# A change to a kernel

A Trainium2 kernel in raw Bass. Each change is traced through the code before it is run; then its result is given, and at the end why.

## The inputs

From the reference program:

~~~python
kernel_name = 'mk_decoder_preln_d1_seqx_r4_7b4e37'
~~~

The reference program's inputs, by name, type and shape:

~~~text
x: float32 [2, 512, 1024]
ctx_4096: float32 [2, 1024, 1024]
L0_attn_Wq: float32 [1024, 4096]
L0_attn_Wk: float32 [1024, 1024]
L0_attn_Wv: float32 [1024, 1024]
L0_attn_Wo: float32 [4096, 1024]
L0_xattn_x1_scale: float32 [1]
L0_xattn_x1_zp: float32 [1]
L0_xattn_x2_scale: float32 [1]
L0_xattn_x2_zp: float32 [1]
L0_ffn_A_w: float32 [512, 1024]
L0_ffn_B_w: float32 [1024, 512]
L0_ffn_Wq_w: float32 [16, 1024]
L0_ffn_keys: float32 [64, 16]
~~~

## The kernel

This version passes the check below. Parts that the changes do not touch are left out, as marked.

~~~python
from contextlib import ExitStack
import numpy as np
import concourse.bass as bass
from concourse import mybir
BACC = {"dynamic_dma_scratch_size": 2048}
P = 128
ALU = mybir.AluOpType
ACT = mybir.ActivationFunctionType
F32 = mybir.dt.float32
F32R = mybir.dt.float32r
BF16 = mybir.dt.bfloat16
HEAD = 128
# ... lines 13 to 32 left out
SUMS = {"S1": 1, "S3": 2, "S2": 3, "S4": 4}
# ... lines 34 to 49 left out
UNITS = 64
HALVES = 16
SEQ = ("P1", "P6", "P2", "P7", "P5", "P4", "P3")
NARROW_HEADS = ([("q", h) for h in range(4, 16, 2)] + [("k", 4)] + [("q", h) for h in range(16, 26, 2)] + [("k", 6)]
                + [("q", h) for h in range(26, 32, 2)])
NARROW = len(NARROW_HEADS)
JOBS = 7 * NARROW
# ... lines 57 to 59 left out
JOB_UNIT = [u for u, p in PLACES[:JOBS]]
LAST_JOB_UNIT = JOB_UNIT[-1]
SHORT = [u for u in range(2, LAST_JOB_UNIT + 1) if (u, 1) not in JOB_AT]
# ... lines 63 to 65 left out
PAIRS = 8
FIRST_STEPS = 2 * PAIRS
STEP_AT = {(u, p): 2 * n + p for n, u in enumerate(range(UNITS + 1 - PAIRS, UNITS + 1)) for p in (0, 1)}
EARLY = 2 * PAIRS + PAIRS // 2
WO_PIECES = [(n, q) for n in (0, 1, 3, 2) for q in range(PAIRS)]
O_STORES = {(0, 0): ("A00", "S2", "S3", "S4"), (1, 0): ("S1",), (0, 1): ("A01",), (1, 1): ("N11",)}
def build(nc, x, ctx_in, Wq, Wk, Wv, Wo, x1s, x1z, x2s, x2z, A_w, B_w, Wr, keys, cos_in, sin_in, out):
# ... lines 73 to 80 left out
    def hold(es, mark=""):
        def sb(name, shape, dt):
            return es.enter_context(nc.sbuf_tensor(name, shape, dt))
        def sem(name):
            return es.enter_context(nc.semaphore(mark + name))
        return sb, sem
    with ExitStack() as whole:
# ... lines 88 to 100 left out
        banks = whole.enter_context(nc.psum_tensor("banks", [P, 8, 512], F32))
        qk_dram = nc.dram_tensor("qk_dram", [GROUPS * (HPG + 1), NB, P, H], F32, kind="Internal").ap()
        v_dram = nc.dram_tensor("v_dram", [NB * S, GROUPS * HEAD], F32, kind="Internal").ap()
        o_dram = {n: nc.dram_tensor(f"o_{n}", [2 * PAIRS, P, H], F32, kind="Internal").ap()
                  for n in ("A00", "A01", "N11", "S1", "S2", "S3", "S4")}
# ... lines 106 to 159 left out
        with ExitStack() as es:
# ... lines 161 to 169 left out
            shared = (resid, ident, identb, stats, moments, rstd, lnw, mean_rstd, scal, calc, scl, one, raw,
                      a_rows, b_rows, q2, ctx_pairs, q1, row_sum, banks, KT, TT, TPB, H)
# ... lines 172 to 190 left out
def quant_constants(nc, scal, calc, D, link):
    S1, Z1, S2, Z2 = (scal[:, n:n + 1] for n in range(4))
    R1, R2, Z1M, Z2M, S12, COL, ROW, BOTH, T0, T1 = (calc[:, n:n + 1] for n in range(10))
    nc.vector.reciprocal(R1, S1)
    nc.vector.reciprocal(R2, S2)
    nc.vector.tensor_scalar(Z1M, Z1, -MIDDLE, None, ALU.add)
    nc.vector.tensor_scalar(Z2M, Z2, -MIDDLE, None, ALU.add)
    link(nc.vector.tensor_tensor(S12, S1, S2, ALU.mult))
# ... lines 199 to 216 left out
def attention(nc, held, es, x_t, Wq, Wk, Wv, Wo, cos_in, sin_in, quant_in, ctx_rows, qk_dram, v_dram, o_dram,
              A_w, B_w, pair_kept, proj, heads, narrow, outp, resid, ident, identb, stats, moments, rstd, lnw, mean_rstd, scal,
              calc, scl, one, raw, a_rows, b_rows, q2, ctx_pairs, q1, row_sum, banks, KT, TT, TPB, H):
# ... lines 220 to 229 left out
    score = banks[:, 0:3, :]
    turned = banks[:, 3:5, :]
    mixed = banks[:, 5, :]
# ... lines 233 to 259 left out
    job_done, job_p1, job_read, turn_made = sem("job_done"), sem("job_p1"), sem("job_read"), sem("turn_made")
    q_kept = [sem(f"q_kept{n}") for n in range(2)]
    s_added = {n: sem(f"added_{n}") for n in ("S1", "S2", "S3", "S4")}
# ... lines 263 to 267 left out
    step_done, out_read, wt_first, wt_sum = sem("step_done"), sem("out_read"), sem("wt_first"), sem("wt_sum")
# ... lines 269 to 271 left out
    def alpha(s, fb):
        return banks[:, (6 if s in (1, 2) else 0) + fb, :]
    def beta(fb):
        return banks[:, 2 + fb, :]
    def gamma(s, fb):
        return banks[:, (6 if s == LASTP else 4) + fb, :]
# ... lines 278 to 305 left out
    def fill_bank(f):
        return banks[:, 6 + f % 2 if f in (4, 5) else 2 + f % 4 if f < 24 else 2 + f % 2, :
# ... lines 308 to 318 left out
        kind, head = NARROW_HEADS[e]
        return (Wk, head, head) if kind == "k" else (Wq, head, GROUPS + head)
    def panel_of(kind, head):
        return NARROW_HEADS.index((kind, head - head % 2))
    def turning_job(u):
        return 7 * panel_of("q", 4 * (u // 8) + u % 4) + 5 + batch_of(u) if u >= 8 else None
    def steps_of(u):
        return [STEP_AT[u, p] for p in (0, 1) if (u, p) in STEP_AT]
    def job_bank(j):
        return banks[:, 6 + j % 2, :]
# ... lines 329 to 356 left out
    def step_bank(m, t):
        return banks[:, 4 * (m % 2) + t, :]
    def step_banks(m, tp):
        return banks[:, 4 * (m % 2) + 2 * tp:4 * (m % 2) + 2 * tp + 2, :]
# ... lines 361 to 369 left out
    def _(sp):
# ... lines 371 to 415 left out
        def keep_turned(j):
# ... lines 417 to 420 left out
            sp.wait_ge(turn_made, 2 * e + b + 1)
            for n, (x, y) in enumerate(((0, 1), (1, 0))):
                rows = slice(64 * n, 64 * n + 64)
                sp.dma_start(qk_dram[head + n, b, 64 * x:64 * x + 64], made_half(b, 0)[rows, :]).then_inc(q_kept[b], 16)
                sp.dma_start(qk_dram[head + n, b, 64 * y:64 * y + 64], made_half(b, 1)[rows, :]).then_inc(q_kept[b], 16)
# ... lines 426 to 448 left out
        def load_first(f):
# ... lines 450 to 452 left out
            if f < 2:
                sp.wait_ge(job_read, 6 * NARROW - 1 + f)
# ... lines 455 to 460 left out
        def load_step(s):
# ... lines 462 to 466 left out
            name = {"P2": "A01", "P3": "S4", "P6": "S2", "P7": "S3", "P5": "S1", "P4": "N11"}[OUT[m]]
            if q == 0 and name[0] == "S":
                sp.wait_ge(s_added[name], 16 * {"S1": 3, "S2": 7, "S3": 4, "S4": 10}[name])
            elif q == PAIRS - 2 and name in ("S1", "S2", "S4"):
                sp.wait_ge(s_added[name], 16 * {"S1": 4, "S2": 8, "S4": 12}[name])
# ... lines 472 to 515 left out
        for u in range(1, UNITS):
# ... lines 517 to 519 left out
            if u == LAST_JOB_UNIT:
                load_first(0)
            if u == LAST_JOB_UNIT + 1:
# ... lines 523 to 527 left out
            if u == LAST_JOB_UNIT + 1:
# ... lines 529 to 531 left out
            for j in jobs_of(u):
                if j % 7 == 6 and j // 7 + 2 < NARROW:
                    load_narrow(j // 7 + 2)
            if u == LAST_JOB_UNIT:
                load_first(1)
            if 2 <= u <= LAST_JOB_UNIT + 1:
# ... lines 538 to 544 left out
            if u > LAST_JOB_UNIT + 1:
# ... lines 546 to 581 left out
    def _(pool):
# ... lines 583 to 589 left out
        def w_low(n):
            s, p = ORDER[n]
            pool.wait_ge(w_hi, n + 1)
            nc.gpsimd.tensor_tensor(wring[:, 1, n % 3, :], factor(s, p), as32(wring[:, 0, n % 3, :]),
                                    ALU.subtract).then_inc(w_lo, 1)
        def weight_sum(s, name):
            use = 16 * (s // 2 + 1)
            if name == "S1":
# ... lines 598 to 600 left out
            elif name == "S3":
                nc.gpsimd.tensor_tensor(quarter(s, "A10"), quarter(s, "A00"), quarter(s, "A10"),
                                        ALU.subtract).then_inc(w_sum, 1)
            elif name == "S2":
                pool.wait_ge(w_sum, 4 * s + SUMS["S3"])
                nc.gpsimd.tensor_tensor(quarter(s, "A00"), ta[:], quarter(s, "A00"), ALU.subtract).then_inc(w_sum, 1)
            else:
                pool.wait_ge(w_sum, 4 * s + SUMS["S2"])
                nc.gpsimd.tensor_tensor(quarter(s, "A01"), quarter(s, "A01"), quarter(s, "A00"),
                                        ALU.subtract).then_inc(w_sum, 1)
        def t1(t):
            pool.wait_ge(t3_sum, TPB)
            nc.gpsimd.tensor_tensor(right(t, 0), right(t, 0), left(t, 0), ALU.subtract).then_inc(t_sum, 1)
        def t4(t):
            pool.wait_ge(t_sum, 2 * TPB)
            pool.wait_ge(fill_turned, TPB + t + 1)
            nc.gpsimd.tensor_tensor(left(t, 1), left(t, 1), left(t, 0), ALU.subtract).then_inc(t_sum, 1)
        def k_low(h):
            pool.wait_ge(kv_hi, 2 * h + 1)
            nc.gpsimd.tensor_tensor(kT[1][:, h % 2, :], kv_raw[:, 0, :], as32(kT[0][:, h % 2, :]),
                                    ALU.subtract).then_inc(kv_lo, 1)
        def v_low(h):
            pool.wait_ge(kv_hi, 2 * h + 2)
            nc.gpsimd.tensor_tensor(vv[1][:, h % 2, :, :], kv_raw[:, 1, :].rearrange("p (j c) -> p j c", c=HEAD),
                                    as32(vv[0][:, h % 2, :, :]), ALU.subtract).then_inc(kv_lo, 1)
        def q_low(u):
            pool.wait_ge(q_hi, u + 1)
            nc.gpsimd.tensor_tensor(qh[1][:, u % 2, :], q_raw[:, u % 2, :], as32(qh[0][:, u % 2, :]),
                                    ALU.subtract).then_inc(q_lo, 1)
        def narrow_low(j):
            pool.wait_ge(n_hi, j + 1)
            nc.gpsimd.tensor_tensor(split(n_ring(1, j)), n_factor(j), split(as32(n_ring(0, j))), ALU.subtract
                                    ).then_inc(n_lo, 1)
            if j % 7 == 0:
                e = j // 7
                pool.wait_ge(n_lo, j + 1)
                pool.wait_ge(n_sum, 4 * e + SUMS["S3"])
                nc.gpsimd.tensor_tensor(n_quarter(e, "A00"), split(n_ta[:]), n_quarter(e, "A00"),
                                        ALU.subtract).then_inc(n_sum, 1)
        def narrow_sums(j):
            e, use = j // 7, 16 * (j // 14 + 1)
            if j % 7 == 0:
                if e:
                    pool.wait_ge(n_lo, 7 * (e - 1) + SEQ.index("P5") + 1)
# ... lines 645 to 647 left out
                nc.gpsimd.tensor_tensor(n_quarter(e, "A10"), n_quarter(e, "A00"), n_quarter(e, "A10"),
                                        ALU.subtract).then_inc(n_sum, 1)
            elif j % 7 == 6:
                pool.wait_ge(n_sum, 4 * e + SUMS["S2"])
                nc.gpsimd.tensor_tensor(n_quarter(e, "A01"), n_quarter(e, "A01"), n_quarter(e, "A00"),
                                        ALU.subtract).then_inc(n_sum, 1)
        def turn_added(j):
# ... lines 655 to 659 left out
            if b:
                nc.gpsimd.tensor_tensor(x, q_made[:, 1, :], x, ALU.subtract)
                nc.gpsimd.tensor_tensor(y, y, q_made[:, 0, :], ALU.add).then_inc(turn_made, 1)
            else:
                nc.gpsimd.tensor_tensor(x, x, q_made[:, 0, :], ALU.subtract)
                nc.gpsimd.tensor_tensor(y, q_made[:, 1, :], y, ALU.add).then_inc(turn_made, 1)
        def accumulate(name, source, g, before):
            k = 4 * (g % 4)
            if before:
                pool.wait_ge(s_added[name], 16 * before)
            nc.gpsimd.dma_start(out=o_dram[name][k:k + 4].rearrange("k p c -> (k p) c"),
                                in_=o_dram[source][k:k + 4].rearrange("k p c -> (k p) c"),
                                accum_op=ALU.add, max_dma_last_dim=8192).then_inc(s_added[name], 16)
        def accumulate_negated(g, n):
            if n == 0:
                for v in (8 * g + 6, 8 * g + 7):
                    pool.wait_ge(o_kept[v % 2], o_count(v))
            if g < 4:
                accumulate(("S2", "S3", "S4")[n], "S1", g, g)
            else:
                accumulate(("S4", "S2", "S1")[n], "N11", g, (4 + 2 * (g - 4) + 1, g, g - 4)[n])
        def accumulate_plain(g):
            for n in (8 * g + 2, 8 * g + 3):
                pool.wait_ge(o_kept[n % 2], o_count(n))
            accumulate("S4", "A01", g, 4 + 2 * (g - 4))
        def first_low(f):
            pool.wait_ge(fa_hi, f + 1)
            nc.gpsimd.tensor_tensor(oa[1][:, f % 2, :, 0:256], oraw[:, f % 2, :, 0:256],
                                    as32(oa[0][:, f % 2, :, 0:256]), ALU.subtract).then_inc(fa_lo, 1)
        pool.wait_ge(ln_out_v, 3)
        w_low(0)
        w_low(1)
        w_low(2)
        weight_sum(0, "S1")
        w_low(3)
        pool.wait_ge(ln_out_v, 5)
        weight_sum(0, "S3")
# ... lines 697 to 702 left out
        weight_sum(0, "S2")
        for n in range(5, len(ORDER)):
            s, p = ORDER[n]
            if s >= 2 and p == "P2":
                weight_sum(s, "S1")
            if s == 1 and p == "P6":
                weight_sum(s, "S1")
            if s >= 1 and p == "P6":
                weight_sum(s, "S3")
                weight_sum(s, "S2")
            if p == "P3":
                weight_sum(s, "S4")
            w_low(n)
        k_low(0)
        v_low(0)
        q_low(0)
        q_low(1)
        for j in jobs_of(1):
            narrow_sums(j)
# ... lines 722 to 727 stand in the diff
                narrow_low(j)
            for p in (1, 2):
                if (u - 1, p) in JOB_AT:
                    turn_added(JOB_AT[u - 1, p])
            for j in jobs_of(u + 1)[1:]:
                narrow_low(j)
            if u == LAST_JOB_UNIT:
# ... lines 735 to 741 stand in the diff
                    first_low(f)
            if u % 4 == 2:
                if (u, 0) in JOB_AT:
                    turn_added(JOB_AT[u, 0])
                if half_of(u) + 1 < HALVES:
                    k_low(half_of(u) + 1)
# ... lines 748 to 754 stand in the diff
        pool.wait_ge(pair_added, PAIRED // 2)
        nc.gpsimd.tensor_copy(identb, ident[:]).then_inc(ident_made, 1)
        nc.gpsimd.memset(one, 1.0).then_inc(one_made, 1)
        pool.wait_ge(step_done, 2)
        accumulate_plain(GROUPS - 1)
        accumulate_negated(GROUPS - 1, 0)
        pool.wait_ge(step_done, PAIRS + 2)
        accumulate_negated(GROUPS - 2, 1)
        pool.wait_ge(step_done, PAIRS + 5)
        accumulate_negated(GROUPS - 1, 1)
        pool.wait_ge(step_done, 2 * PAIRS + 2)
        accumulate_negated(GROUPS - 2, 2)
        pool.wait_ge(step_done, 3 * PAIRS)
        accumulate_negated(GROUPS - 1, 2)
    @block.scalar
    def _(act):
# ... lines 771 to 792 left out
        def w_high(n):
# ... lines 794 to 798 left out
            else:
                act.wait_ge(w_sum, 4 * s + SUMS[{"P6": "S2", "P7": "S3", "P5": "S1", "P3": "S4"}[p]])
# ... lines 801 to 816 left out
        def narrow_high(j):
# ... lines 818 to 821 left out
                act.wait_ge(p_done, done(LASTP, "P5", 1))
            else:
                act.wait_ge(job_done, j - 3)
            if p in ("P1", "P2", "P4"):
                act.wait_ge(n_in[e % 2][int(FACTOR[p][2])], 16 * (e // 2 + 1))
            else:
                act.wait_ge(n_sum, 4 * e + SUMS[{"P6": "S2", "P7": "S3", "P5": "S1", "P3": "S4"}[p]])
            nc.scalar.copy(split(n_ring(0, j)), n_factor(j)).then_inc(n_hi, 1)
        def keep_job(j):
            if SEQ[j % 7] == "P1":
                act.wait_ge(job_done, j + 1)
                nc.scalar.copy(n_p1[:], job_bank(j)).then_inc(job_p1, 1)
        def first_high(f):
            q = f % PAIRS
            act.wait_ge(o_in[f % 2], 16 * (f // 2 + 1))
# ... lines 837 to 843 stand in the diff
            nc.scalar.copy(oa[0][:, f % 2, :, 0:256], oraw[:, f % 2, :, 0:256]).then_inc(fa_hi, 1)
            act.wait_ge(w00_in[q // 4], 64)
            nc.scalar.copy(ob[0][:, f % 2, :, :], w00[:, 2 * q:2 * q + 2, :]).then_inc(fb_hi, 1)
        def keep_second_pass():
            act.wait_ge(first_done, FIRST_STEPS)
            for n in range(2):
                nc.scalar.copy(p1[:, 2 + n, :], banks[:, 6 + n, :]).then_inc(first_read, 1)
        def step_high(s):
            m, q = s // PAIRS, s % PAIRS
            act.wait_ge(o_in[s % 2], 16 * (FIRST_STEPS // 2 + s // 2 + 1))
            if s < 2:
                act.wait_ge(first_done, FIRST_STEPS - 1 + s)
            else:
                act.wait_ge(step_done, s - 1)
            nc.scalar.copy(oa[0][:, s % 2, :, :], oraw[:, s % 2, :, :]).then_inc(oa_hi, 1)
# ... lines 859 to 940 left out
        for u in range(UNITS):
# ... lines 942 to 948 left out
            if u == LAST_JOB_UNIT + 1:
# ... lines 950 to 962 left out
            if (u + 1, 0) in STEP_AT:
                first_high(STEP_AT[u + 1, 0])
            if (u, 0) in JOB_AT:
                keep_job(JOB_AT[u, 0])
            if (u + 1, 1) in STEP_AT and u > LAST_JOB_UNIT:
                first_high(STEP_AT[u + 1, 1])
# ... lines 969 to 990 left out
    def _(dve):
# ... lines 992 to 1005 left out
        def fill_low(f):
            dve.wait_ge(fill_hi, f + 1)
            nc.vector.tensor_tensor(fill_place(f, 1), fill_bank(f), as32(fill_place(f, 0)),
                                    ALU.subtract).then_inc(fill_lo, 1)
        def t3(t):
            dve.wait_ge(fill_turned, FILLED["P3"] - TPB + t + 1)
            nc.vector.tensor_tensor(right(t, 1), right(t, 1), right(t, 0), ALU.subtract).then_inc(t3_sum, 1)
# ... lines 1013 to 1083 left out
        def read_job(j):
# ... lines 1085 to 1104 left out
            elif p == "P4":
                if e:
                    dve.wait_ge(turn_made, 2 * e)
# ... lines 1108 to 1112 left out
            else:
                dve.wait_ge(job_read, 6 * e + 4)
                dve.wait_ge(turn_made, 2 * e + 1)
# ... lines 1116 to 1125 left out
        def probs_low(u):
            for c in range(3):
                sl = slice(chunk_at(u, c), chunk_at(u, c) + CHUNK_WIDTH[c])
                dve.wait_ge(pT_hi, 3 * u + c + 1)
                nc.vector.tensor_tensor(pT[1][:, sl], turned_chunk(turned, mixed, c), as32(pT[0][:, sl]),
                                        ALU.subtract).then_inc(pT_lo, 1)
# ... lines 1132 to 1149 left out
        def add_pair(u):
# ... lines 1151 to 1154 left out
            nc.vector.tensor_tensor(o_st[0][:, H - P:H], o_st[0][:, H - P:H], turned[:, 1, 0:P],
                                    ALU.subtract if batch_of(u) else ALU.add).then_inc(pair_added, 1)
        def first_weight_low(f):
            q = f % PAIRS
            dve.wait_ge(fb_hi, f + 1)
            nc.vector.tensor_tensor(ob[1][:, f % 2, :, :], w00[:, 2 * q:2 * q + 2, :], as32(ob[0][:, f % 2, :, :]),
                                    ALU.subtract).then_inc(fb_lo, 1)
        def keep_first_pass():
            dve.wait_ge(first_done, PAIRS)
            for n in range(2):
                nc.vector.tensor_copy(p1[:, n, :], banks[:, 6 + n, :]).then_inc(first_read, 1)
        def step_low(s):
            m, q = s // PAIRS, s % PAIRS
            dve.wait_ge(oa_hi, s + 1)
            nc.vector.tensor_tensor(oa[1][:, s % 2, :, :], oraw[:, s % 2, :, :], as32(oa[0][:, s % 2, :, :]),
                                    ALU.subtract).then_inc(oa_lo, 1)
            dve.wait_ge(ob_hi, s + 1)
            nc.vector.tensor_tensor(ob[1][:, s % 2, :, :], out_factor(m, q), as32(ob[0][:, s % 2, :, :]),
                                    ALU.subtract).then_inc(ob_lo, 1)
        def wt(m, q):
            b00, b10, b11, b01 = (w00[:, 2 * q:2 * q + 2, :], w10[:, 2 * q:2 * q + 2, :], w11[:, 2 * q:2 * q + 2, :],
                                  w01_pair(q))
            if m == 0:
                dve.wait_ge(w01_in[q // 4], 64)
                nc.vector.tensor_tensor(b01, b01, b00, ALU.subtract).then_inc(wt_first, 1)
            elif m == 1:
                dve.wait_ge(wt_first, q + 1)
                nc.vector.tensor_tensor(b11, b11, b01, ALU.subtract).then_inc(wt_sum, 1)
            elif m == 2:
                dve.wait_ge(wt_sum, q + 1)
                nc.vector.tensor_tensor(b00, b11, b00, ALU.subtract).then_inc(wt_sum, 1)
            else:
                nc.vector.tensor_tensor(b10, b10, b11, ALU.subtract).then_inc(wt_sum, 1)
        def rows(b, half, tp):
            t = TPB * b + 2 * tp
            return resid[:, t:t + 2, half * 512:half * 512 + 512]
        def p1_pair(tp):
            return p1[:, 2 * tp:2 * tp + 2, :]
        def read_banks(m):
            p = OUT[m]
            dve.wait_ge(step_done, PAIRS * (m + 1))
            for tp in range(2):
                b = step_banks(m, tp)
                if p == "P2":
                    dve.wait_ge(first_read, 4)
                    for t in (2 * tp, 2 * tp + 1):
                        dve.wait_ge(x_in[t], 32)
                    nc.vector.tensor_tensor(rows(0, 0, tp), b, rows(0, 0, tp), ALU.add).then_inc(out_read, 1)
                elif p == "P3":
                    nc.vector.tensor_tensor(rows(0, 1, tp), b, rows(0, 1, tp), ALU.add).then_inc(out_read, 1)
                elif p == "P6":
# ... lines 1206 to 1214 stand in the diff
            for tp in range(2):
                if p == "P2":
                    link(nc.vector.tensor_tensor(rows(0, 0, tp), p1_pair(tp), rows(0, 0, tp), ALU.add))
                elif p == "P6":
                    link(nc.vector.tensor_tensor(rows(0, 1, tp), p1_pair(tp), rows(0, 1, tp), ALU.add))
        def add_copy(tp, half):
            dve.wait_ge(out_read, 2 * OUT.index("P7") + 2)
            for t in (2 * tp, 2 * tp + 1):
                dve.wait_ge(x_in[TPB + t], 32)
            link(nc.vector.tensor_tensor(rows(1, half, tp), p1_pair(tp), rows(1, half, tp), ALU.add))
        def quant_ctx(n):
            dve.wait_ge(c_scaled, n + 1)
            nc.vector.tensor_scalar(raw[:, n % 2, :], raw[:, n % 2, :], 255.0, MAGIC, ALU.min, ALU.add
                                    ).then_inc(c_rounded, 1)
        def pair_ctx(q):
            dve.wait_ge(c_quant, 2 * q + 2)
            nc.vector.tensor_tensor(ctx_pairs[:, q, :], q2[:, 2 * q, :], q2[:, 2 * q + 1, :], ALU.add)
# ... lines 1232 to 1289 left out
                break
            c11(s, 0)
            c11(s, 1)
            if s in TURNED:
                c11_turn(s, 0)
                c11_turn(s, 1)
            c01(s, 0)
            c01(s, 1)
            if s == 1:
                dve.wait_ge(scal_in, 64)
                quant_constants(nc, scal, calc, D, link)
        c11(LASTP, 0)
        dve.wait_ge(mask_made, 1)
        for u in range(UNITS):
            if u > 0:
# ... lines 1305 to 1311 stand in the diff
            if u == 0:
                c11(LASTP, 1)
            if u == 1:
                c01(LASTP, 1)
            if u in SHORT:
                normalise(u)
            if (u - 1, 2) in JOB_AT:
# ... lines 1319 to 1325 stand in the diff
            if 0 < u <= PAIRED and u % 2 == 0:
                add_pair(u - 1)
            if u == 0:
                c01(LASTP, 0)
            if (u, 0) in JOB_AT:
                read_job(JOB_AT[u, 0])
            if (u, 2) in JOB_AT:
                read_job(JOB_AT[u, 1])
            if (u, 1) in STEP_AT and STEP_AT[u, 1] == PAIRS - 1:
                keep_first_pass()
            if (u + 1, 0) in STEP_AT:
                first_weight_low(STEP_AT[u + 1, 0])
        probs_low(UNITS - 1)
        first_weight_low(FIRST_STEPS - 1)
        for s in range(STEPS):
            m, q = s // PAIRS, s % PAIRS
            step_low(s)
            if 4 <= s < 4 + PAIRS:
                wt(0, s - 4)
            if 1 <= m < 4:
# ... lines 1346 to 1362 stand in the diff
        round_rows(nc, raw[:, 0, :], q1[:, 0, :], row_sum[:, 0:1], link)
    @block.tensor
    def _(pe):
        pe.wait_ge(ident_made, 1)
        def fill(f):
            p, t = FILLS[f]
            if p in ("P1", "P2"):
                pe.wait_ge(ln_out_v if SCALED[t][0] == "v" else ln_out_a, SCALED[t][1])
                src = left(t, 0 if p == "P1" else 1)
            elif p == "P3":
                pe.wait_ge(ln_out_v if SCALED[TPB + t][0] == "v" else ln_out_a, SCALED[TPB + t][1])
                src = right(t, 1)
            elif p == "P7":
                pe.wait_ge(t3_sum, t + 1)
# ... lines 1377 to 1505 left out
        def first_step(f):
# ... lines 1507 to 1509 left out
            if f == 0:
                pe.wait_ge(job_read, 6 * NARROW)
            if f == PAIRS:
                pe.wait_ge(first_read, 2)
            for k in range(2):
                for n in range(2):
                    for i, (a, c) in enumerate(PASSES):
                        ins = nc.tensor.matmul(banks[:, 6 + n, :], oa[a][:, f % 2, k, n * P:(n + 1) * P],
# ... lines 1518 to 1520 left out
        def place(u, n):
            if (u, n) in JOB_AT:
                job(JOB_AT[u, n])
            if (u, n) in STEP_AT:
                first_step(STEP_AT[u, n])
        def step(s):
# ... lines 1527 to 1535 left out
            if q == 0 and m >= 2:
                pe.wait_ge(out_read, 2 * (m - 1))
# ... lines 1538 to 1543 left out
            ins.then_inc(step_done, 1)
        for n in range(WARM):
            nc.tensor.transpose(banks[:, 7, 0:P], ident[:], ident[:])
# ... lines 1547 to 1581 left out
        pe.wait_ge(out_read, 10)
# ... lines 1583 to 1588 left out
def mix_and_experts(nc, held, es, out_t, Wr, keys, bT, resid, ident, identb, stats, moments, rstd, lnw, mean_rstd,
                    scal, calc, scl, one, raw, a_rows, b_rows, q2, ctx_pairs, q1, row_sum, banks, KT, TT, TPB, H):
# ... lines 1591 to 1605 left out
    keysT = sb("keysT", [ROUTER, EXPERTS], F32)
    v1 = raw
    q1T = sb("q1T", [P, 2, KT, P], BF16)
    part = sb("part", [P, 2, 512], F32)
    norm = sb("norm", [P, D], F32)
    xe = [sb(f"xe_{n}", [P, KT, P], F32R) for n in ("hi", "lo")]
    zg = sb("zg", [P, N], F32)
    zT = [sb(f"zT_{n}", [P, NT, P], F32R) for n in ("hi", "lo")]
    seen = sb("seen", [P, EXPERTS], F32)
    left = sb("left", [P, 2, EXPERTS], F32)
    weight = sb("weight", [P, 3, EXPERTS], F32)
    top = sb("top", [P, 2, 8], F32)
    peak = sb("peak", [P, 3], F32)
    pb = [banks[:, 0, :], banks[:, 1, :]]
    HALF = (EXPERTS + N) // 2
# ... lines 1621 to 1627 stand in the diff
    dve_link = sem("dve_link_e")
    v_scaled, v_quant, q_turned, q_copied = sem("v_scaled"), sem("v_quant"), sem("q_turned"), sem("q_copied")
    q_moved = sem("q_moved")
    f_turned, f_hi, f_lo = sem("f_turned"), sem("f_hi"), sem("f_lo")
    p_done = sem("p_done")
    sum_done, col_done = sem("sum_done"), sem("col_done")
    last_read = sem("last_read")
    row_done = sem("row_done")
    col_added = sem("col_added")
    var2, root2, scl2 = sem("var2"), sem("root2"), sem("scl2")
    m_read, m_added = sem("m_read"), sem("m_added")
    var3, root3, scale3 = sem("var3"), sem("root3"), sem("scale3")
    n_done = sem("n_done")
    mT_done, mT_hi, mT_lo = sem("mT_done"), sem("mT_hi"), sem("mT_lo")
    s_read = sem("s_read")
    z_done, z_gated = sem("z_done"), sem("z_gated")
    peak_done, exp_done = sem("peak_done"), sem("exp_done_e")
# ... lines 1645 to 1651 stand in the diff
        if i + AHEAD < TT:
            pb_order += [("mul", 2 * (i + AHEAD)), ("mul", 2 * (i + AHEAD) + 1)]
        if i == 0:
            lb_order += [("b", f) for f in range(6)]
        if i >= 1:
            lb_order += [("z", i - 1)]
            pb_order += [("out", 2 * (i - 1)), ("out", 2 * (i - 1) + 1)]
        if i == 1:
            lb_order += [("b", f) for f in range(6, 8)]
        if i + 1 < TT:
            lb_order += [("x", 2 * i + 2), ("x", 2 * i + 3)]
    lb_order += [("z", TT - 1)]
    pb_order += [("out", 2 * TT - 2), ("out", 2 * TT - 1)]
    LB = {f: n for n, f in enumerate(lb_order)}
    in_lb = [f for f in lb_order if f[0] != "z"]
    IN_LB = {f: n for n, f in enumerate(in_lb)}
    PB = {f: n for n, f in enumerate(pb_order)}
    def target(kind, f):
        if kind == "x":
            return [x[:, 4 * (f % 2):4 * (f % 2) + 4, :] for x in xe]
        if kind == "a":
            return [x[:, 4 * (f % 2):4 * (f % 2) + 4, (f // 2) * P:(f // 2 + 1) * P] for x in aT]
        if kind == "b":
# ... lines 1675 to 1681 stand in the diff
        sp.dma_start(kraw[:], keys).then_inc(k_in, 16)
        sp.dma_start(rraw[:], Wr).then_inc(r_in, 16)
        def move_turned(t):
            sp.wait_ge(v_quant, t)
            sp.wait_ge(p_done, PB["mul", 2 * (t - 2) + 1] + 1)
            if t > BY_PE:
                sp.wait_ge(q_moved, 16 * (t - BY_PE))
            sp.dma_start(q1T[:, t % 2, :, :], q1[:, t % 2, :], transpose=True).then_inc(q_moved, 16)
        move_turned(BY_PE)
        for t in range(TT - 1):
            if t + 4 < TT:
                move_turned(t + 4)
            sp.wait_ge(o_added, 2 * t + 2)
            sp.dma_start(out_t[t], resid[:, t, :]).then_inc(stored, 16)
        for half in range(2):
# ... lines 1697 to 1710 left out
    def _(act):
# ... lines 1712 to 1722 left out
        def copy_turned(t):
            act.wait_ge(q_turned, t + 1)
            if t == 2:
                act.wait_ge(p_done, PB["mul", 2 * (t - 2) + 1] + 1)
            nc.scalar.copy(q1T[:, t % 2, :, :], qb).then_inc(q_copied, 1)
        def high(kind, f):
            act.wait_ge(f_turned, LB[kind, f] + 1)
            if kind == "x" and f >= 2:
                act.wait_ge(z_done, f // 2)
            if kind == "z" and f >= 1:
                act.wait_ge(p_done, PB["out", 2 * f - 1] + 1)
            if kind == "k":
                nc.scalar.copy(keysT[:], filled(kind, f)[0:ROUTER, 0, 0:EXPERTS]).then_inc(f_hi, 1)
            else:
                nc.scalar.copy(target(kind, f)[0], filled(kind, f)).then_inc(f_hi, 1)
# ... lines 1738 to 1749 left out
        def normalise(t):
            act.wait_ge(scale3, t + 1)
            if t >= 1:
                act.wait_ge(f_turned, LB["x", 2 * t - 1] + 1)
            nc.scalar.activation(norm[:], resid[:, t, :], ACT.Identity, bias=mean_rstd[:, t:t + 1],
                                 scale=rstd[:, t:t + 1]).then_inc(n_done, 1)
        def column_term(n):
            act.wait_ge(sum_done, n + 1)
            nc.scalar.activation(colterm[:, n // 2, (n % 2) * 512:(n % 2) * 512 + 512], banks[:, n, :],
                                 ACT.Identity, bias=BOTH, scale=COL).then_inc(col_done, 1)
        def exponentials(t):
            act.wait_ge(peak_done, t + 1)
            nc.scalar.activation(weight[:, 0, :], seen[:], ACT.Exp, bias=peak[:, 0:1]).then_inc(exp_done, 1)
        def highs(kind, fills):
            for f in fills:
                high(kind, f)
        column_term(0)
        column_term(1)
        copy_turned(0)
# ... lines 1769 to 1779 stand in the diff
        high("a", 4)
        read_product(1)
        act.wait_ge(mT_done, 1)
        nc.scalar.copy(mT[0], mb.rearrange("p (k e) -> p k e", e=EXPERTS)).then_inc(mT_hi, 1)
        highs("a", range(5, 8))
        copy_turned(2)
        highs("x", range(2))
        highs("b", range(2))
        late_root(0)
        root(1)
        highs("b", range(2, 4))
        read_product(2)
        normalise(1)
        highs("b", range(4, 6))
        exponentials(0)
        highs("x", (2, 3))
        high("z", 0)
        root(2)
        normalise(2)
        highs("b", range(6, 8))
# ... lines 1800 to 1802 left out
        highs("x", (4, 5))
        read_product(4)
        root(3)
        high("z", 1)
        normalise(3)
        scale_tile(5)
        for i in range(2, TT):
# ... lines 1810 to 1815 left out
            if i > 2:
                high("z", i - 1)
# ... lines 1818 to 1822 left out
            if i + 1 < TT:
                highs("x", (2 * i + 2, 2 * i + 3))
            if i + 2 < TT:
                normalise(i + 2)
        high("z", TT - 1)
    @block.vector
    def _(dve):
# ... lines 1830 to 1852 left out
        def low(kind, f):
            dve.wait_ge(f_hi, LB[kind, f] + 1)
            if kind == "k":
                dve.wait_ge(f_lo, LB[kind, f])
                dve.sem_inc(f_lo, 1)
                return
            h, l = target(kind, f)
            nc.vector.tensor_tensor(l, filled(kind, f), h.bitcast(F32), ALU.subtract).then_inc(f_lo, 1)
# ... lines 1861 to 1879 left out
        def gate(t):
# ... lines 1881 to 1893 left out
            if t >= 1:
                dve.wait_ge(f_turned, LB["z", t - 1] + 1)
# ... lines 1896 to 1898 left out
                    zg[:, lo * RANK:hi * RANK].rearrange("p (e r) -> p e r", r=RANK),
                    bank[:, at:at + n * RANK].rearrange("p (e r) -> p e r", r=RANK),
                    weight[:, 2, lo:hi].unsqueeze(2).to_broadcast([P, n, RANK]), ALU.mult)
            ins.then_inc(z_gated, 1)
        def add_out(t, half):
            sl = slice(half * 512, half * 512 + 512)
            n = PB["out", 2 * t + half]
            dve.wait_ge(p_done, n + 1)
            nc.vector.tensor_tensor(resid[:, t, sl], pb[n % 2], resid[:, t, sl], ALU.add).then_inc(o_added, 1)
        def lows(kind, fills):
            for f in fills:
                low(kind, f)
        for n in (1, 0):
            ts = slice(TPB + 2 * n, TPB + 2 * n + 2)
# ... lines 1913 to 1927 stand in the diff
        low("a", 5)
        dve.wait_ge(mT_hi, 1)
        nc.vector.tensor_tensor(mT[1], mb.rearrange("p (k e) -> p k e", e=EXPERTS), mT[0].bitcast(F32),
                                ALU.subtract).then_inc(mT_lo, 1)
        lows("a", range(6, 8))
        lows("x", range(2))
        late_stats(TPB + 1)
        add_product(1)
        product_stats(1)
        row_term(2)
        lows("b", range(2))
        scale_of(1)
        quantise(3)
        lows("b", range(2, 4))
        add_product(2)
        lows("b", range(4, 6))
        gate(0)
        lows("x", (2, 3))
        product_stats(2)
        low("z", 0)
# ... lines 1948 to 1950 left out
        lows("b", range(6, 8))
# ... lines 1952 to 1956 left out
        lows("x", (4, 5))
# ... lines 1958 to 1962 left out
        low("z", 1)
        for i in range(2, TT):
            if 2 < i < TT - AHEAD:
                add_product(i + AHEAD)
            if i > 2:
                low("z", i - 1)
# ... lines 1969 to 1977 left out
            if i + 1 < TT:
                lows("x", (2 * i + 2, 2 * i + 3))
# ... lines 1980 to 1984 left out
        low("z", TT - 1)
        add_out(TT - 1, 0)
        add_out(TT - 1, 1)
    @block.tensor
    def _(pe):
        def pb_free(kind, f):
            n = PB[kind, f] - 2
            if n < 0:
                return
            was = pb_order[n][0]
            pe.wait_ge({"mul": m_read, "out": o_added}[was], sum(x[0] == was for x in pb_order[:n + 1]))
        def turn_fill(kind, f):
            b = filled(kind, f)
            if kind == "a" and f < 2:
                pe.wait_ge(last_read, 2)
# ... lines 2000 to 2007 stand in the diff
                blocks = [(b[:, k, :], norm[:, (4 * (f % 2) + k) * P:(4 * (f % 2) + k + 1) * P]) for k in range(4)]
            elif kind == "a":
                blocks = [(b[:, k, :], a_rows[:, f // 2, (4 * (f % 2) + k) * P:(4 * (f % 2) + k + 1) * P])
                          for k in range(4)]
            elif kind == "b":
                blocks = [(b[:, j, :], b_rows[:, f, j * P:(j + 1) * P]) for j in range(NT)]
            elif kind == "k":
                pe.wait_ge(k_in, 16)
                blocks = [(b[0:ROUTER, 0, 0:EXPERTS], kraw[:])]
            else:
                pe.wait_ge(z_gated, f + 1)
                blocks = [(b[:, j, :], zg[:, j * P:(j + 1) * P]) for j in range(NT)]
            for dst, src in blocks:
                rows = src.shape[0]
                ins = nc.tensor.transpose(dst, src, ident[0:rows, 0:rows])
            ins.then_inc(f_turned, 1)
        def turn_quantised(t):
            if t == 0:
                pe.wait_ge(last_read, 1)
            if t >= 1:
                pe.wait_ge(v_quant, t)
                pe.wait_ge(q_copied, t)
            for k in range(KT):
                ins = nc.tensor.transpose(qb[:, k, :], q1[:, t % 2, k * P:(k + 1) * P], identb[:])
            ins.then_inc(q_turned, 1)
        def multiply(t):
            if t < BY_PE:
                pe.wait_ge(q_copied, t + 1)
            else:
                pe.wait_ge(q_moved, 16 * (t - BY_PE + 1))
            if t == 0:
                pe.wait_ge(col_done, 2)
            for half in range(2):
                pb_free("mul", 2 * t + half)
                for k in range(KT):
                    ins = nc.tensor.matmul(pb[PB["mul", 2 * t + half] % 2], q1T[:, t % 2, k, :],
                                           q2[:, (t // TPB) * KT + k, half * 512:half * 512 + 512],
                                           start=(k == 0), stop=(k == KT - 1))
                ins.then_inc(p_done, 1)
        def router_matrix():
            pe.wait_ge(r_in, 16)
            pe.wait_ge(f_hi, LB["k", 0] + 1)
# ... lines 2050 to 2054 left out
        def hidden(t, ks):
            if ks[0] == 0:
                pe.wait_ge(f_lo, LB["x", 2 * t + 1] + 1)
# ... lines 2058 to 2068 left out
        def expand_last():
            t = TT - 1
            pe.wait_ge(f_hi, LB["z", t] + 1)
            for half in range(2):
# ... lines 2073 to 2078 left out
                if half == 0:
                    pe.wait_ge(f_lo, LB["z", t] + 1)
# ... lines 2081 to 2084 left out
        def expand(t, halves):
# ... lines 2086 to 2088 left out
            pe.wait_ge(f_lo, (LB["z", t] if t else LB["b", KT - 1]) + 1)
# ... lines 2090 to 2094 left out
                                               bT[c][:, j, half * 512:half * 512 + 512],
                                               start=(j == 0 and p == 0), stop=(j == NT - 1 and p == 2))
                ins.then_inc(p_done, 1)
        def turn_fills(kind, fills):
            for f in fills:
                turn_fill(kind, f)
        def column_sum(n):
            for k in range(KT // 2):
                ins = nc.tensor.matmul(banks[:, n, :], one[:],
                                       ctx_pairs[:, (n // 2) * (KT // 2) + k, (n % 2) * 512:(n % 2) * 512 + 512],
                                       start=(k == 0), stop=(k == KT // 2 - 1))
            ins.then_inc(sum_done, 1)
        column_sum(0)
        column_sum(1)
        turn_quantised(0)
# ... lines 2110 to 2119 stand in the diff
        turn_fills("a", range(5, 7))
        turn_quantised(2)
        turn_fill("a", 7)
        turn_fills("x", range(2))
        for i in range(TT):
            if i + AHEAD < TT:
                multiply(i + AHEAD)
            if i == 0:
                turn_fills("b", range(2))
            if i >= 1:
                turn_fill("z", i - 1)
            hidden(i, range(0, KT // 2))
            if i == 0:
                turn_fills("b", range(2, 4))
            if i == 1:
                turn_fills("b", range(6, 8))
            hidden(i, range(KT // 2, KT))
            if i == 0:
                turn_fills("b", range(4, 6))
            if i + 1 < TT:
                turn_fills("x", (2 * i + 2, 2 * i + 3))
# ... lines 2141 to 2144 left out
        turn_fill("z", TT - 1)
# ... lines 2146 to 2169 left out
~~~

## The check

Each version is built for the chip and then run in the instruction-level simulator with its race detector on. The run must end, and the outputs must be finite and agree with the reference within bounds. A version can fail by a data race, a semaphore race, a deadlock, NaN or inf, wrong values, a read of memory that it has not written, or a refusal by the build. The simulator fills memory that was never written with NaN and refuses most reads of bytes that still belong to an earlier tile.

## Change 1, to the kernel above

~~~diff
--- before.py
+++ after.py
@@ -722,6 +722,8 @@
         for u in range(UNITS):
             if (u - 1, 0) in JOB_AT and u - 1 < LAST_JOB_UNIT and u % 4 != 3:
                 turn_added(JOB_AT[u - 1, 0])
+            if u == LAST_JOB_UNIT + 1:
+                first_low(1)
             if u >= 1 and u + 1 < UNITS:
                 q_low(u + 1)
             for j in jobs_of(u + 1)[:1]:
@@ -735,7 +737,7 @@
                 first_low(0)
                 turn_added(JOBS - 1)
             elif u == LAST_JOB_UNIT + 1:
-                for f in range(1, 4):
+                for f in range(2, 4):
                     first_low(f)
             else:
                 for f in steps_of(u + 1):
@@ -748,7 +750,9 @@
                     v_low(half_of(u) + 1)
             for j in jobs_of(u + 2):
                 narrow_sums(j)
-            if 2 <= u % 8 <= (4 if u < 56 else 2) and u >= 8:
+            if 8 <= u < 40 and u % 8 in (4, 5, 7):
+                accumulate_negated(u // 8 - 1, (4, 5, 7).index(u % 8))
+            if 2 <= u % 8 <= (4 if u < 56 else 2) and u >= 40:
                 accumulate_negated(u // 8 - 1, u % 8 - 2)
             if u % 8 == 6 and 32 <= u < 56:
                 accumulate_plain(u // 8)
@@ -837,7 +841,6 @@
             if f == 0:
                 act.wait_ge(job_done, JOBS)
             if f == 1:
-                act.wait_ge(turn_made, 2 * NARROW)
                 act.wait_ge(q_kept[0], 64 * NARROW)
             if f >= 2:
                 act.wait_ge(first_done, f - 1)
@@ -1206,9 +1209,11 @@
                     nc.vector.tensor_tensor(p1_pair(tp), p1_pair(tp), b, ALU.subtract).then_inc(out_read, 1)
                 elif p == "P7":
                     nc.vector.tensor_tensor(p1_pair(tp), p1_pair(tp), b, ALU.add).then_inc(out_read, 1)
-                else:
-                    nc.vector.tensor_tensor(rows(1, 1, tp), rows(1, 1, tp), b, ALU.subtract)
-                    nc.vector.tensor_tensor(rows(0, 1, tp), rows(0, 1, tp), b, ALU.subtract).then_inc(out_read, 1)
+        def read_banks_twice(m, tp):
+            dve.wait_ge(step_done, PAIRS * (m + 1))
+            b = step_banks(m, tp)
+            nc.vector.tensor_tensor(rows(1, 1, tp), rows(1, 1, tp), b, ALU.subtract)
+            nc.vector.tensor_tensor(rows(0, 1, tp), rows(0, 1, tp), b, ALU.subtract).then_inc(out_read, 1)
         def add_copies(m):
             p = OUT[m]
             dve.wait_ge(out_read, 2 * m + 2)
@@ -1305,7 +1310,7 @@
                 if u == 1:
                     dve.wait_ge(st[0], 16 * (TILES - 8) // 4)
                     dve.wait_ge(st[1], 16 * (TILES - 8) // 4)
-                if (u, 1) in STEP_AT and u > LAST_JOB_UNIT + 1:
+                if u == LAST_JOB_UNIT + 3:
                     first_weight_low(STEP_AT[u, 1])
                 probs_low(u - 1)
             peaks(u)
@@ -1319,7 +1324,7 @@
                 read_job(JOB_AT[u - 1, 2])
             elif (u - 1, 1) in JOB_AT:
                 read_job(JOB_AT[u - 1, 1])
-            if u == LAST_JOB_UNIT + 1:
+            if (u, 1) in STEP_AT and u != LAST_JOB_UNIT + 3:
                 first_weight_low(STEP_AT[u, 1])
             if u not in SHORT:
                 normalise(u)
@@ -1346,17 +1351,21 @@
                 wt(m, q)
             elif m >= 4:
                 quant_ctx(s - 4 * PAIRS)
-            if m == 5 and q < PAIRS - 1:
-                pair_ctx(q)
-            if m >= 1 and q == (6 if m == 1 else 1):
+            if m == 5 and q >= 2:
+                pair_ctx(q - 2)
+            if m == 5 and 1 <= q <= 2:
+                read_banks_twice(4, q - 1)
+            if 1 <= m < 5 and q == (6 if m == 1 else 1):
                 read_banks(m - 1)
-            if m >= 1 and q == (7 if m == 1 else 2):
+            if 1 <= m < 5 and q == (7 if m == 1 else 2):
                 add_copies(m - 1)
             if m == 4 and 3 <= q < 7:
                 add_copy((q - 3) // 2, (q - 3) % 2)
             if m == 5 and 3 <= q < 3 + TPB:
                 row_stats(nc, resid, stats, moments, q - 3, link)
         row_scale_in(nc, moments, lnw, slice(0, TPB), var_ready)
+        pair_ctx(PAIRS - 2)
+        dve.wait_ge(out_read, 10)
         quant_rows(0)
         pair_ctx(PAIRS - 1)
         dve.wait_ge(c_scaled, 2 * KT + 1)
@@ -1621,7 +1630,7 @@
     EXPERTS_A = (HALF - EXPERTS) // RANK
     hb = [banks[:, 2, :], banks[:, 3, :]]
     mb = hb[0]
-    lb = [banks[:, n, :].rearrange("p (k c) -> p k c", c=P) for n in (4, 5)]
+    lb = [banks[:, n, :].rearrange("p (k c) -> p k c", c=P) for n in (4, 5, 7)]
     zb = banks[:, 6, :].rearrange("p (k c) -> p k c", c=P)
     qb = banks[:, 6, :].bitcast(BF16).rearrange("p (k c) -> p k c", c=P)
     r_in, k_in = sem("r_in"), sem("k_in")
@@ -1645,7 +1654,7 @@
     o_added, stored = sem("o_added"), sem("stored")
     Z1, S12 = scal[:, 1:2], calc[:, 4:5]
     COL, ROW, BOTH = (calc[:, n:n + 1] for n in (5, 6, 7))
-    lb_order = [("a", 0), ("a", 1), ("k", 0)] + [("a", f) for f in range(2, 8)]
+    lb_order = [("a", f) for f in range(4)] + [("k", 0)] + [("a", f) for f in range(4, 8)]
     pb_order = [("mul", m) for m in range(2 * AHEAD)]
     lb_order += [("x", 0), ("x", 1)]
     for i in range(TT):
@@ -1675,7 +1684,7 @@
             return [x[:, :, f * P:(f + 1) * P] for x in bT]
         return [x[:] for x in zT]
     def filled(kind, f):
-        return zb if kind == "z" else lb[IN_LB[kind, f] % 2]
+        return zb if kind == "z" else lb[IN_LB[kind, f] % 3]
     block = es.enter_context(nc.Block())
     @block.sync
     def _(sp):
@@ -1769,11 +1778,12 @@
         column_term(2)
         column_term(3)
         highs("a", range(2))
-        high("k", 0)
+        copy_turned(1)
+        high("a", 2)
         scale_tile(2)
         read_product(0)
-        copy_turned(1)
-        highs("a", range(2, 4))
+        high("a", 3)
+        high("k", 0)
         scale_tile(3)
         root(0)
         normalise(0)
@@ -1913,15 +1923,14 @@
             nc.vector.tensor_tensor(resid[:, ts, 0:512], resid[:, ts, 0:512], banks[:, 4 + 2 * n:6 + 2 * n, :],
                                     ALU.subtract).then_inc(last_read, 1)
         quantise(1)
-        lows("a", range(2))
-        low("k", 0)
         row_term(0)
         late_stats(TPB)
+        lows("a", range(3))
         add_product(0)
         product_stats(0)
-        low("a", 2)
+        low("a", 3)
+        low("k", 0)
         scale_of(0)
-        low("a", 3)
         row_term(1)
         quantise(2)
         low("a", 4)
@@ -2000,8 +2009,8 @@
             if kind == "z":
                 if f == 0:
                     pe.wait_ge(q_copied, BY_PE)
-            elif IN_LB[kind, f] >= 2:
-                pe.wait_ge(f_lo, LB[in_lb[IN_LB[kind, f] - 2]] + 1)
+            elif IN_LB[kind, f] >= 3:
+                pe.wait_ge(f_lo, LB[in_lb[IN_LB[kind, f] - 3]] + 1)
             if kind == "x":
                 if f % 2 == 0:
                     pe.wait_ge(n_done, f // 2 + 1)
@@ -2110,10 +2119,11 @@
         column_sum(2)
         column_sum(3)
         turn_fills("a", range(2))
+        turn_quantised(1)
+        turn_fill("a", 2)
+        multiply(0)
+        turn_fill("a", 3)
         turn_fill("k", 0)
-        multiply(0)
-        turn_quantised(1)
-        turn_fills("a", range(2, 4))
         multiply(1)
         turn_fill("a", 4)
         router_matrix()
~~~

### Trace

1. Hunks in diff order.
- Pool loop: `first_low(1)` moves to the top of unit LAST_JOB_UNIT+1; the later loop there becomes `range(2, 4)` (`fa_hi`, `fa_lo`, `oa[1]`, `oraw`).
- Pool loop: `accumulate_negated` for u in 8..39 moves from u%8 in 2,3,4 to 4,5,7 (`s_added`, `o_dram`).
- `first_high`: the wait `turn_made >= 2 * NARROW` goes for f == 1.
- `read_banks`: the last branch becomes `read_banks_twice(m, tp)` (banks 0-3 for m = 4, `resid`, `out_read`).
- DVE loop: `first_weight_low(STEP_AT[u, 1])` is early only at LAST_JOB_UNIT+3, otherwise late.
- DVE tail: `pair_ctx` is shifted by two, the read of m = 4 is split over q = 1, 2, `add_copies(4)` is dropped, and an `out_read, 10` wait is added.
- `mix_and_experts`: `lb` gets a third bank (7), `lb_order` puts `k` after `a3`, and the act, DVE and PE orders change to match, with the reuse distance at 3.

2. Unit numbers. `STEP_AT` starts at u = 57, with (57,0)=0, (57,1)=1, (58,0)=2, (59,0)=4. Pool runs `first_low(0)` at LAST_JOB_UNIT, f up to 3 at LAST_JOB_UNIT+1, and `steps_of(u + 1)` after that. For f = 4 to be next, LAST_JOB_UNIT+3 = 59, so LAST_JOB_UNIT = 56. `NARROW_HEADS` has 6+1+5+1+3 = 16 entries and JOBS = 112.

3. `first_low(1)` at u = 57 waits for `fa_hi >= 2`. The act side needs `o_in[1]`, `q_kept[0] >= 64*16` and the weights `w00_in`. The pool half of the turned data, `turn_added(JOBS - 1)`, is issued at u = 56, before this wait. The printed lines show no cycle here. The order stays f = 0, 1, 2, 3, so the counts of `fa_lo` hold.

4. Removed `turn_made` wait. Does `q_kept[0] >= 64 * NARROW` imply it? SP waits for `turn_made >= 2e + b + 1`, so the last b = 0 store implies only 31, not 32. Whether `oa[0]` slot 1 shares bytes with `q_made` or the b = 1 half lies in the omitted allocations. This stays undecided and is not used for the verdict.

5. Accumulation schedule. `accumulate_negated(g, n)` with g < 4 calls `accumulate(("S2", "S3", "S4")[n], "S1", g, g)`. Its wait is `s_added[name] >= 16 * before`, and each DMA adds 16. The new trips are:
- u = 12, 13, 15: g = 0, giving S2, S3, S4 with before = 0. Afterwards `s_added["S4"]` reaches 16.
- u = 20, 21, 23: g = 1 waits for 16. S4 reaches 32.
- u = 28, 29, 31: g = 2 waits for 32. S4 reaches 48.
- u = 36, 37, 39: g = 3 waits for 48. S4 would reach 64 only after the issue at u = 39.

6. Does any other addition to S4 stand near these? `if u % 8 == 6 and 32 <= u < 56: accumulate_plain(u // 8)` is unchanged. Its first trip is u = 38, g = 4, and it runs `accumulate("S4", "A01", g, 4 + 2 * (g - 4))`, so before = 4 and Pool waits for `s_added["S4"] >= 64`.

7. At u = 38 the S4 additions issued so far are those of u = 15, 23 and 31, which is 48. The fourth is `accumulate_negated(3, 2)` at u = 39, later in the same Pool program. Formerly it was at u = 36 (u%8 == 4), before u = 38. The wait for 64 stands in front of the only instruction that can bring 48 to 64.

8. Could something else raise `s_added["S4"]`? The total SP expects is `"S4": 12`. There are four from g = 0..3, then one plain and one negated for each of g = 4..7, which makes 8; 4 + 8 = 12. That accounts for every increment, so the initial store of S4 through `O_STORES` adds none. Even one stray increment would contradict the chain of `before` values, where g = 1 waits for exactly 16. The wait cannot be met.

9. Consequence: Pool stops at u = 38. `q_low(40)` and later, `k_low`, `v_low` and the narrow lows never run, so PE starves, then act, DVE and SP. S1 is not affected: only g ≥ 6 adds to it.

10. Late `first_weight_low`. For u = 58 and 60..63 it follows the read of the previous unit's job, as u = 57 did. The order of f stays 0, 1, 2, ...: f for (u,0) is made at the end of u-1 and f for (u,1) in u. `keep_first_pass` at u = 60 (f = 7) comes after it. f = 15 is issued after the loop. No new cycle is visible, though the PE placement is omitted.

11. Tail. `read_banks_twice(4, 0)` at q = 1 and `(4, 1)` at q = 2 wait for `step_done >= 40`, and `out_read` goes from 8 to 10. PE at m = 5 needs 8, and the later wait needs 10; both counts fit. However, `add_copies(4)` carried the only printed wait for `out_read >= 10` before `row_stats` at q = 3. That call reads `resid` rows just written by DVE. The Trainium skill's Vector engine page says the DRAIN does not make a same-engine read-after-write safe without a semaphore. `row_stats` itself is unseen, so this is a possible race, and it comes much later than u = 38.

12. Expert fills. The sequences in act, DVE and PE are all a0, a1, a2, a3, k, a4. LB of k is 4, and `low("k")` waits for `f_lo >= 4`, met by a0..a3. Bank 7 is filled first by a2, behind PE's `last_read >= 2` of a0, which covers both DVE reads of banks 4-7. Reuse at distance 3 waits for the low of the fill three back. `turn_quantised(1)` waits for `q_copied >= 1`, `copy_turned(1)` follows a1's high, and `quantise(1)` comes first on DVE. This part holds.

13. Weighing. The self-wait on Pool at u = 38 holds on every schedule and comes before the tail race of step 11. The `turn_made` question of step 4 falls at u = 56 or 57 and is never reached. The forecast is a hang: Pool waits for `s_added["S4"] >= 64` with 48 reached, and the addition that is missing stands behind that wait.

Verdict before the run: it deadlocks (chance of passing: 2 in 100).

### Result

The version deadlocked.

~~~text
DeadlockException: Deadlock detected!
simulate(): machine quiescent with 22 timeline(s) still parked — deadlock:
  core 0 I-11671: parked on SemWait { wait: SyncWait { sync_type: semaphore, id: 160, ant_name: Some("q_lo"), wait_mode: sem_ge_imm, wait_value: Some(41), wait_reg: None }, receive_overhead_ns: 12 }
  core 0 I-1656: parked on SemWait { wait: SyncWait { sync_type: semaphore, id: 191, ant_name: Some("added_S4"), wait_mode: sem_ge_imm, wait_value: Some(64), wait_reg: None }, receive_overhead_ns: 8 }
  core 0 I-3605: parked on SemWait { wait: SyncWait { sync_type: semaphore, id: 162, ant_name: Some("masked_done"), wait_mode: sem_ge_imm, wait_value: Some(161), wait_reg: None }, receive_overhead_ns: 8 }
[cut]
~~~

## Trying a fix

Steps 6 to 8 hold: I-1656 is Pool's `added_S4` wait for 64 at u = 38; the fourth addition stands at u = 39. `q_lo` 41 follows. `accumulate_plain` must come after it. Step 11's lost `out_read` wait is mended before `row_stats` too. The message is cut.

~~~diff
--- before.py
+++ after.py
@@ -755,5 +755,5 @@
             if 2 <= u % 8 <= (4 if u < 56 else 2) and u >= 40:
                 accumulate_negated(u // 8 - 1, u % 8 - 2)
-            if u % 8 == 6 and 32 <= u < 56:
+            if u % 8 == 7 and 32 <= u < 56:
                 accumulate_plain(u // 8)
         pool.wait_ge(pair_added, PAIRED // 2)
@@ -1363,4 +1363,5 @@
                 add_copy((q - 3) // 2, (q - 3) % 2)
             if m == 5 and 3 <= q < 3 + TPB:
+                dve.wait_ge(out_read, 10)
                 row_stats(nc, resid, stats, moments, q - 3, link)
         row_scale_in(nc, moments, lnw, slice(0, TPB), var_ready)
~~~

At u = 39 the negated addition is issued first and brings `s_added["S4"]` to 64; the plain one then makes 80, which u = 42 needs. Trips at 47 and 55 keep the `before` values 6 and 8. Both reads that raise `out_read` to 10 precede q = 3. The remaining risk is a fault the hang hid, chiefly the removed `turn_made` wait or the earlier `first_low(1)`, which rest on left-out lines. Chance of passing: 77 in 100.

The patched version passed the check.

The run confirms that with the plain addition at u = 39 the count of 64 is reached; the patched version was not run on a chip. It cures the fault and keeps the change's trips. Given up: the plain additions of g = 5 and 6 also move, and at u = 39 Pool waits for the addition just issued. Giving g = 3's S4 an earlier trip would also do. The need of the wait before `row_stats` is unproven.

## Why change 1 failed

The rule is in the code: an in-order program cannot pass a wait whose only remaining increment it issues later. A chip would hang too. Before the change, u % 8 == 4 put the S4 addition of g = 3 at u = 36, two units ahead of the plain one; no wait tied the two trips together beyond the `before` count.

The trace in hindsight. The forecast was right, and by the true cause: steps 5 to 8 decide it. Step 9 is false in "only g ≥ 6 adds to it": `("S4", "S2", "S1")[n]` adds to S1 for g = 4 to 7, four times, as `"S1": 4` says. Step 10 is false in "it follows the read of the previous unit's job" for u = 58 and 60..63, and for u = 57 too: the last job is at u = 56 and is read in that unit, so no job is read in these; only the place in the loop is the same as at u = 57. Step 8's claim that no store increments S4 rests partly on left-out lines; the message agrees with it. Step 4 leaves the `turn_made` wait open; the patched version still lacks it, and its pass shows only that the simulator accepts this. Step 11's `row_stats` read stays undecided here without the added wait, since `row_stats` is not printed.

To carry over. When additions chained by a semaphore count are moved to other loop trips, list the issuing engine's program order per semaphore, including unchanged additions in the same loop, and check that each awaited count is issued before its wait.
